# A change to a kernel

A Trainium2 kernel in raw Bass. Each change is traced through the code before it is run; then its result is given, and at the end why.

## The inputs

From the reference program:

~~~python
kernel_name = 'mk_vit_tower_cls_d1_tok_img1024_r4_e984e3'
~~~

The reference program's inputs, by name, type and shape:

~~~text
x: float32 [32, 3, 96, 96]
cls_tok: float32 [1, 1, 256]
L0_tok_W: float32 [256, 768]
L0_tok_b: float32 [256]
L0_tok_class_token: float32 [1, 1, 256]
L0_tok_pos_embedding: float32 [1, 37, 256]
L0_attn_wq_lat: float32 [256, 64]
L0_attn_wk_lat: float32 [256, 64]
L0_attn_wv_lat: float32 [256, 64]
L0_attn_wq_heads: float32 [64, 256]
L0_attn_wk_heads: float32 [64, 256]
L0_attn_wv_heads: float32 [64, 256]
L0_attn_w_proj: float32 [256, 256]
L0_attn_b_proj: float32 [256]
L0_ffn_Win: float32 [256, 64]
L0_ffn_bin_: float32 [64]
L0_ffn_W1: float32 [64, 16]
L0_ffn_b1: float32 [64, 16]
L0_ffn_W2: float32 [64, 16]
L0_ffn_b2: float32 [64]
L0_ffn_Wout: float32 [64, 256]
L0_ffn_bout: float32 [256]
~~~

## The kernel

This version passes the check below. Parts that the changes do not touch are left out, as marked.

~~~python
from contextlib import ExitStack
import concourse.bass as bass
from concourse import mybir
F32 = mybir.dt.float32
BF16 = mybir.dt.bfloat16
ALU = mybir.AluOpType
ACT = mybir.ActivationFunctionType
AX_X = mybir.AxisListType.X
IMAGES = 32
PATCH = 16
GRID = 6
NP = GRID * GRID
T = NP + 2
D = 256
DC = D // 128
KIN = 3 * PATCH * PATCH
KC = KIN // 128
LAT = 64
HEADS = 16
HD = D // HEADS
STRIPS = HEADS // 2
ROWS = 4
M = 64
INNER = 16
KH = INNER // 2
QB = 4
NQ = IMAGES // QB
QT = QB * T
WARM = 11
HALF = QT // 2
S3 = 3
CH = [(0, 3), (3, 3), (6, 2)]
VW = HD + 1
EPS = 1e-5
SCALE = float(HD) ** -0.5
SMALL = {"ident": 128, "causal": T, "parity": 2, "side": 2, "block": STRIPS, "tok_bias": DC, "cls2": 2 * DC,
         "pos0": DC, "pos": DC * NP, "bproj": DC, "bout": DC, "fbin": 1, "fw1": KH, "fb1": KH, "fw2": KH, "fb2": 1}
ATT_W = {"wlat": DC * 3 * LAT, "wqk_heads": D, "wv_heads": D}
FFN_W = {"wproj": DC * D, "win": DC * 2 * M, "wout": D}
def columns(fields, name):
    names = list(fields)
    start = sum(fields[n] for n in names[:names.index(name)])
    return slice(start, start + fields[name])
def build(nc, xT, wT, small_in, att_w_in, ffn_w_in, out):
    with ExitStack() as ctx:
        def sb(name, shape, dt=F32):
            return ctx.enter_context(nc.sbuf_tensor(name, shape, dt))
        def ps(name, shape):
            return ctx.enter_context(nc.psum_tensor(name, shape, F32))
        def sem(name):
            return ctx.enter_context(nc.semaphore(name))
# ... lines 52 to 58 left out
        side = small[:, columns(SMALL, "side")]
# ... lines 60 to 67 left out
        fw1, fb1 = small[:, columns(SMALL, "fw1")], small[:, columns(SMALL, "fb1")]
        fw2, fb2 = small[:, columns(SMALL, "fw2")], small[:, columns(SMALL, "fb2")]
# ... lines 70 to 94 left out
        Kz = sb("Kz", [128, DC, QB, 2, T])
# ... lines 96 to 98 left out
        P = sb("P", [HALF, QB, STRIPS, T])
        PT = sb("PT", [S3 * T, QB, len(CH), 2 * T])
        rsum = sb("rsum", [64 + T, 2, STRIPS * 2])
        y = sb("y", [64 + T, 2, D])
        yT = sb("yT", [128, DC, QB, T])
        h2T = sb("h2T", [128, DC, QT])
        h2_bias = sb("h2_bias", [128, NQ, DC, QT])
        st2 = sb("st2", [HALF, 2, 6])
        mv2 = sb("mv2", [HALF, 2, 2])
        ve2 = sb("ve2", [HALF, 2])
        rstd2 = sb("rstd2", [HALF, 2])
        xn2 = sb("xn2", [HALF, 2, D])
        xn2T = sb("xn2T", [128, DC, QT])
        s = sb("s", [128, QT])
        hid = sb("hid", [128, KH, QT])
        hidw = sb("hidw", [128, KH + 1, QT])
        g = sb("g", [128, QT])
        o = sb("o", [128, DC, QT])
        bank = ps("bank", [128, 8, 512])
        def halves_in(n, width=QT):
            return bank[:, n, 0:DC * width].rearrange("p (c n) -> p c n", c=DC)
        def tiles_in(n):
            return bank[0:HALF, n, :].rearrange("p (t d) -> p t d", t=2)
        def PT_in(n):
            return bank[0:S3 * T, n, 0:2 * len(CH) * 2 * T].rearrange("p (b j n) -> p b j n", b=2, j=len(CH))
        def v_in(n):
            return bank[0:S3 * T, n, :].rearrange("p (b d) -> p b d", b=2)
        def s_in(n):
            return bank[:, n, 0:QT]
        hT1_ps, hT2_ps, h1_ps = halves_in(5, QB * NP), halves_in(0, QB * NP), tiles_in(1)
        scores = bank[0:HALF, 0:ROWS, 0:QB * 2 * T].rearrange("p r (n k) -> p r n k", k=T)
# ... lines 130 to 136 left out
        v_ps = [v_in(6), v_in(7)]
        yT_ps = [bank[:, u, 0:DC * 2 * T].rearrange("p (c t n) -> p c t n", c=DC, t=2) for u in range(2)]
        xnT_ps = halves_in(3)
        q_ps, k_ps = halves_in(4), halves_in(5)
# ... lines 141 to 149 left out
        psum_clear, set_dve, set_pool = sem("psum_clear"), sem("set_dve"), sem("set_pool")
# ... lines 151 to 156 left out
        V_done, V_copied, V_kept = sem("V_done"), sem("V_copied"), sem("V_kept")
        Q_done, Q_kept = sem("Q_done"), sem("Q_kept")
        K_done, K_kept = sem("K_done"), sem("K_kept")
        S_done, max_done, sub_done, exp_done = sem("S_done"), sem("max_done"), sem("sub_done"), sem("exp_done")
        PT_done, PT_kept = sem("PT_done"), sem("PT_kept")
        y_done, rsum_done, y_made = sem("y_done"), sem("rsum_done"), sem("y_made")
        yT_done, yT_kept = sem("yT_done"), sem("yT_kept")
        proj_done, h2T_made, h2_done = sem("proj_done"), sem("h2T_made"), sem("h2_done")
        h_bias_made, h2_bias_made = sem("h_bias_made"), sem("h2_bias_made")
        st2_done, mv2_done, ve2_done, rstd2_done, xn2_made = (
            sem("st2_done"), sem("mv2_done"), sem("ve2_done"), sem("rstd2_done"), sem("xn2_made"))
        xn2T_done, xn2T_kept = sem("xn2T_done"), sem("xn2T_kept")
        s_done, s_kept = sem("s_done"), sem("s_kept")
        hid_made = sem("hid_made")
        affine_made = sem("affine_made")
        hidw_made, g_made = sem("hidw_made"), sem("g_made")
        o_done, o_made, o_out = sem("o_done"), sem("o_made"), sem("o_out")
        x_v = xT.rearrange("q p n -> q p n")
        SET_H = 1 + DC + 2
        SET_DVE = SET_H + 3
        blk = ctx.enter_context(nc.Block())
        def again(n):
            return not isinstance(n, int) or n >= 1
        def steps(eng, step):
            step(0, lambda n: 0 <= n < NQ)
            step(1, lambda n: 0 <= n < NQ)
            with eng.Fori(2, NQ - 2) as q:
                step(q, lambda n: True)
        LAST4, LAST3, LAST2, LAST = NQ - 4, NQ - 3, NQ - 2, NQ - 1
        @blk.sync
        def _(sp):
            sp.dma_start(x_sb[:].rearrange("p k n -> p (k n)"), x_v[0]).then_inc(x_in, 16)
            sp.dma_start(small[:], small_in).then_inc(small_in_sem, 16)
            sp.dma_start(x1_sb[:].rearrange("p k n -> p (k n)"), x_v[1]).then_inc(x1_in, 16)
            sp.dma_start(ffn_w[:], ffn_w_in).then_inc(ffn_w_sem, 16)
            sp.sem_inc(o_out, 16)
            def load(q):
                if isinstance(q, int) and q == 2:
                    sp.wait_ge(hT_done, 2)
                else:
                    sp.wait_ge(hT_done, 2 * q)
                sp.dma_start(x_sb[:].rearrange("p k n -> p (k n)"),
                             x_v[bass.ds(q, 1)].rearrange("a p n -> (a p) n")).then_inc(x_in, 16)
            def store(q):
                sp.wait_ge(o_made, q + 1)
                sp.dma_start(out[bass.ds(q, 1)].rearrange("a p n -> (a p) n"),
                             o[:].rearrange("p c n -> p (c n)")).then_inc(o_out, 16)
            def step(q, have):
                if not isinstance(q, int) or q > 0:
                    load(q + 2)
                if have(q - 2):
                    store(q - 2)
            load(2)
            steps(sp, step)
            for q in (LAST4, LAST3, LAST2, LAST):
                store(q)
            sp.wait_ge(o_out, 16 * (NQ + 1))
        @blk.gpsimd
        def _(pool):
            pool.memset(minus_half[:], -0.5).then_inc(set_pool, 1)
            pool.memset(Vbd[:], 0.0).then_inc(set_pool, 1)
            pool.wait_ge(set_pool, 2)
            pool.wait_ge(small_in_sem, 16)
            for b in range(QB):
                pool.tensor_copy(Vbd[:, b, :, :, HD], block.unsqueeze(2).to_broadcast([S3 * T, STRIPS, 2]))\
                    .then_inc(set_pool, 1)
            def rstd(ve, r, ready, done, n):
                pool.wait_ge(ready, n + 1)
                pool.tensor_tensor(r[:], ve[:], minus_half[:], ALU.pow).then_inc(done, 1)
            def weigh_hidden(q, part):
                rows = slice(part * KH // 2, (part + 1) * KH // 2)
                pool.wait_ge(hid_made, 2 * q + part + 1)
                if again(q) and part == 0:
                    pool.wait_ge(g_made, q)
                pool.tensor_tensor(hidw[:, rows, :], hid[:, rows, :],
                                   fw2[:, rows].unsqueeze(2).to_broadcast([128, KH // 2, QT]), ALU.mult).then_inc(hidw_made, 1)
            def spread_v(q, first_quad=False):
                if not first_quad:
                    pool.wait_ge(y_done, 2 * q)
                for i in range(2):
                    pool.wait_ge(V_copied, 2 * q + i + 1)
                    for b in (2 * i, 2 * i + 1):
                        last = pool.tensor_tensor(
                            Vbd[:, b, :, :, 0:HD], Vc[:, b, :].rearrange("p (s a d) -> p s a d", s=STRIPS, a=2),
                            block.unsqueeze(2).unsqueeze(3).to_broadcast([S3 * T, STRIPS, 2, HD]), ALU.mult)
                last.then_inc(V_kept, 1)
            def add_bproj(q):
                pool.wait_ge(hT_kept, 2 * q + 2)
                pool.tensor_tensor(h_bias[:, bass.ds(q, 1), :, :].rearrange("p a c n -> p (a c) n"),
                                   hT[:].rearrange("p c b t -> p c (b t)"),
                                   bproj.unsqueeze(2).to_broadcast([128, DC, QT]), ALU.add).then_inc(h_bias_made, 1)
            def add_bout(q):
                pool.wait_ge(h2T_made, q + 1)
                pool.tensor_tensor(h2_bias[:, bass.ds(q, 1), :, :].rearrange("p a c n -> p (a c) n"), h2T[:],
                                   boutb.unsqueeze(2).to_broadcast([128, DC, QT]), ALU.add).then_inc(h2_bias_made, 1)
            def rstd1_of(q):
                rstd(ve1, rstd1, ve1_done, rstd1_done, q)
# ... lines 254 to 257 left out
            def step(q, have):
                if have(q + 2):
                    rstd1_of(q + 2)
                    add_bproj(q + 2)
                if have(q - 1):
                    weigh_hidden(q - 1, 0)
                if have(q + 1):
                    spread_v(q + 1)
                rstd(ve2, rstd2, ve2_done, rstd2_done, q)
                add_bout(q)
                if have(q - 1):
                    weigh_hidden(q - 1, 1)
            steps(pool, step)
            weigh_hidden(LAST3, 0)
            spread_v(LAST)
            weigh_hidden(LAST3, 1)
            rstd(ve2, rstd2, ve2_done, rstd2_done, LAST2)
            add_bout(LAST2)
            rstd(ve2, rstd2, ve2_done, rstd2_done, LAST)
            add_bout(LAST)
            weigh_hidden(LAST2, 0)
            weigh_hidden(LAST2, 1)
            weigh_hidden(LAST, 0)
        @blk.scalar
        def _(act):
            for c in range(DC):
                act.dma_start(w_tok[:, c], wT[c]).then_inc(w_tok_in[c], 16)
            act.dma_start(att_w[:], att_w_in).then_inc(att_w_sem, 16)
            act.wait_ge(set_pool, 1)
            act.activation(warm[:], minus_half[0:1, 0:1], ACT.Exp).then_inc(warm_done, 1)
            act.wait_ge(small_in_sem, 16)
            def keep_xnT(q):
                act.wait_ge(xnT_done, q + 1)
                act.activation(xnT[:], xnT_ps, ACT.Copy).then_inc(xnT_kept, 1)
            def keep_lat(q):
                act.wait_ge(lat_done, q + 1)
                if again(q):
                    act.wait_ge(K_done, q)
                    act.wait_ge(V_done, 2 * q)
                act.activation(lat_qk[:], lqk_ps, ACT.Copy).then_inc(lat_kept, 1)
                act.activation(lat_v[:], lv_ps.unsqueeze(2).to_broadcast([LAT, QB, S3, T]), ACT.Copy).then_inc(lat_kept, 1)
            def copy_v(q, i, src):
                if again(q) and i == 0:
                    act.wait_ge(V_kept, q)
                act.wait_ge(V_done, 2 * q + i + 1)
                act.activation(Vc[:, 2 * i:2 * i + 2, :], src, ACT.Copy).then_inc(V_copied, 1)
            def keep_q(q):
                act.wait_ge(Q_done, q + 1)
                if again(q):
                    act.wait_ge(S_done, ROWS * q)
                for a in range(2):
                    act.activation(Qm[:, :, :, a, :].rearrange("p c b t -> p (c b) t"),
                                   q_ps.rearrange("p c (b t) -> p (c b) t", t=T), ACT.Copy,
                                   scale=parity[:, a:a + 1]).then_inc(Q_kept, 1)
            def keep_k(q, src=k_ps):
                act.wait_ge(K_done, q + 1)
                for a in range(2):
                    act.activation(Kz[:, :, :, a, :].rearrange("p c b t -> p (c b) t"),
                                   src.rearrange("p c (b t) -> p (c b) t", t=T), ACT.Copy,
                                   scale=side[:, a:a + 1]).then_inc(K_kept, 1)
            def exponentials(q, r):
                act.wait_ge(sub_done, ROWS * q + r + 1)
                Pr = P[:, :, 2 * r:2 * r + 2, :]
                act.activation(Pr, Pr, ACT.Exp, scale=SCALE).then_inc(exp_done, 1)
            def keep_PT(q, src=PT_ps):
                if again(q):
                    act.wait_ge(y_done, 2 * q)
                for i in range(2):
                    act.wait_ge(PT_done, 2 * q + i + 1)
                    act.activation(PT[:, 2 * i:2 * i + 2, :, :], src[i], ACT.Copy).then_inc(PT_kept, 1)
            def keep_yT(q):
                act.wait_ge(yT_done, q + 1)
                for u in range(2):
                    act.activation(yT[:].rearrange("p c (t u) n -> p c t u n", u=2)[:, :, :, u, :],
                                   yT_ps[u], ACT.Copy).then_inc(yT_kept, 1)
            def keep_xn2T(q, src=xn2T_ps):
                act.wait_ge(xn2T_done, q + 1)
                act.activation(xn2T[:], src, ACT.Copy).then_inc(xn2T_kept, 1)
            def keep_s(q, src=s_ps):
                act.wait_ge(s_done, q + 1)
                if again(q):
                    act.wait_ge(hid_made, 2 * q)
                act.activation(s[:], src, ACT.Identity, bias=fbin[:, 0:1]).then_inc(s_kept, 1)
            def hidden(q, part):
                if part == 0:
                    act.wait_ge(s_kept, q + 1)
                    if again(q):
                        act.wait_ge(hidw_made, 2 * q)
                for k in range(part * KH // 2, (part + 1) * KH // 2):
                    last = act.activation(hid[:, k, :], s[:], ACT.Relu, bias=fb1[:, k:k + 1], scale=fw1[:, k:k + 1])
                last.then_inc(hid_made, 1)
            keep_xnT(0)
            keep_lat(0)
            keep_q(0)
            keep_xnT(1)
            for i in range(2):
                copy_v(0, i, v_ps[i])
            keep_lat(1)
            def step(q, have):
                for r in range(ROWS):
                    exponentials(q, r)
                keep_PT(q)
                if have(q - 1):
                    keep_xn2T(q - 1)
                    keep_s(q - 1)
                    hidden(q - 1, 0)
                if have(q + 1):
                    for i in range(2):
                        copy_v(q + 1, i, v_ps[i])
                keep_yT(q)
                if have(q + 2):
                    keep_xnT(q + 2)
                if have(q + 1):
                    keep_q(q + 1)
                    keep_k(q + 1)
                if have(q - 1):
                    hidden(q - 1, 1)
                if have(q + 2):
                    keep_lat(q + 2)
            steps(act, step)
            exponentials(LAST2, 0)
            keep_q(LAST)
            exponentials(LAST2, 1)
            keep_k(LAST, src=halves_in(7))
            exponentials(LAST2, 2)
            exponentials(LAST2, 3)
            copy_v(LAST, 0, v_in(6))
            keep_PT(LAST2, src=[PT_in(4), PT_in(7)])
            keep_xn2T(LAST3)
            for r in range(ROWS):
                exponentials(LAST, r)
            keep_s(LAST3, src=s_in(7))
            copy_v(LAST, 1, v_in(6))
            hidden(LAST3, 0)
            keep_yT(LAST2)
            keep_PT(LAST, src=[PT_in(3), PT_in(7)])
            hidden(LAST3, 1)
            keep_yT(LAST)
            keep_xn2T(LAST2, src=halves_in(3))
            keep_s(LAST2, src=s_in(7))
            hidden(LAST2, 0)
            keep_xn2T(LAST, src=halves_in(0))
            hidden(LAST2, 1)
            keep_s(LAST, src=s_in(2))
            hidden(LAST, 0)
        @blk.vector
        def _(dve):
            dve.memset(warm_in[:], 0.0).then_inc(warm_set, 1)
            dve.memset(bank[:, 0:2, :], 0.0).then_inc(psum_clear, 1)
            dve.memset(bank[:, 3:5, DC * QT:], 0.0).then_inc(psum_clear, 1)
            dve.memset(rsum[:], 1.0).then_inc(set_dve, 1)
            dve.wait_ge(small_in_sem, 16)
            for c in range(DC):
                dve.tensor_scalar(posb[:, c, :], pos[:, c, :], tok_bias[:, c:c + 1], None, ALU.add).then_inc(set_dve, 1)
            dve.tensor_copy(hT[:, :, :, 0], cls2[:, :, 0].unsqueeze(2).to_broadcast([128, DC, QB])).then_inc(set_dve, 1)
            dve.tensor_tensor(hT[:, :, :, 1], cls2[:, :, 1].unsqueeze(2).to_broadcast([128, DC, QB]),
                              pos0.unsqueeze(2).to_broadcast([128, DC, QB]), ALU.add).then_inc(set_dve, 1)
            dve.wait_ge(set_dve, SET_H)
            def keep_hT(q, src=hT_ps):
                dve.wait_ge(hT_done, 2 * q + 2)
                if again(q):
                    dve.wait_ge(h_done, q)
                    dve.wait_ge(h_bias_made, q)
                for c in range(DC):
                    dve.tensor_tensor(hT[:, c, :, 2:T], src[:, c, :].rearrange("p (b n) -> p b n", b=QB),
                                      posb[:, c, :].unsqueeze(1).to_broadcast([128, QB, NP]), ALU.add).then_inc(hT_kept, 1)
            def stats(src, st, mv, ve, st_done, mv_done, ve_done, n, ready):
                dve.wait_ge(ready, n + 1)
                for t in range(2):
                    dve.bn_stats(st[:, t, :], src[:, t, :]).then_inc(st_done, 1)
                dve.wait_ge(st_done, 2 * n + 2)
                dve.nop(nofuse=True)
                for t in range(2):
                    dve.bn_aggr(mv[:, t, :], st[:, t, :]).then_inc(mv_done, 1)
                dve.wait_ge(mv_done, 2 * n + 2)
                dve.tensor_scalar(ve[:], mv[:, :, 1], EPS, None, ALU.add).then_inc(ve_done, 1)
            def normalize(src, mv, r, dst, r_done, made, n, free):
                dve.wait_ge(r_done, n + 1)
                if again(n):
                    dve.wait_ge(free, n)
                for t in range(2):
                    dve.tensor_scalar(dst[:, t, :], src[:, t, :], mv[:, t, 0:1], r[:, t:t + 1],
                                      ALU.subtract, ALU.mult).then_inc(made, 1)
            def stats1(q, src=h_ps):
                stats(src, st1, mv1, ve1, st1_done, mv1_done, ve1_done, q, h_done)
            def normalize1(q, src=h_ps):
                normalize(src, mv1, rstd1, xn, rstd1_done, xn_made, q, xnT_done)
            def stats2(q, src=h2_ps):
                stats(src, st2, mv2, ve2, st2_done, mv2_done, ve2_done, q, h2_done)
            def normalize2(q, src=h2_ps):
                normalize(src, mv2, rstd2, xn2, rstd2_done, xn2_made, q, xn2T_done)
            def softmax(q):
                if again(q):
                    dve.wait_ge(PT_done, 2 * q)
                def row_max(r):
                    dve.wait_ge(S_done, ROWS * q + r + 1)
                    dve.tensor_reduce(smax[:, r, :], scores[:, r, :, :], AX_X, ALU.max).then_inc(max_done, 1)
                def subtract(r):
                    dve.wait_ge(max_done, ROWS * q + r + 1)
                    dve.tensor_tensor(P[:, :, 2 * r:2 * r + 2, :],
                                      scores[:, r, :, :].rearrange("p (b a) k -> p b a k", b=QB),
                                      smax[:, r, :].rearrange("p (b a) -> p b a", b=QB).unsqueeze(3)
                                      .to_broadcast([HALF, QB, 2, T]), ALU.subtract).then_inc(sub_done, 1)
                row_max(0)
                for r in range(1, ROWS):
                    row_max(r)
                    subtract(r - 1)
                subtract(ROWS - 1)
            def weighted_values(q):
                for t in range(2):
                    dve.wait_ge(y_done, 2 * q + t + 1)
                    for u in range(2):
                        rows = slice(64 * u, 64 * u + T)
                        last = dve.reciprocal(rsum[rows, t, :].rearrange("p (s a) -> p s a", a=2), y_ps[t][rows, :, :, HD])
                    last.then_inc(rsum_done, 1)
                if again(q):
                    dve.wait_ge(yT_done, q)
                for t in range(2):
                    dve.wait_ge(rsum_done, 2 * q + t + 1)
                    dve.tensor_tensor(y[:, t, :].rearrange("p (s a d) -> p s a d", s=STRIPS, a=2),
                                      y_ps[t][:, :, :, 0:HD],
                                      rsum[:, t, :].rearrange("p (s a) -> p s a", a=2).unsqueeze(3)
                                      .to_broadcast([64 + T, STRIPS, 2, HD]), ALU.mult).then_inc(y_made, 1)
            def residual2(q):
                dve.wait_ge(proj_done, q + 1)
                dve.wait_ge(h_bias_made, q + 1)
                if again(q):
                    dve.wait_ge(h2_done, q)
                    dve.wait_ge(h2_bias_made, q)
                dve.tensor_tensor(h2T[:], proj_ps, h_bias[:, bass.ds(q, 1), :, :].rearrange("p a c n -> p (a c) n"),
                                  ALU.add).then_inc(h2T_made, 1)
            def sum_hidden(q):
                dve.wait_ge(hidw_made, 2 * q + 2)
                if again(q):
                    dve.wait_ge(o_done, q)
                dve.tensor_reduce(g[:], hidw[:].rearrange("p k n -> p n k"), AX_X, ALU.add).then_inc(g_made, 1)
            def result(q, src=o_ps):
                dve.wait_ge(o_done, q + 1)
                dve.wait_ge(h2_bias_made, q + 1)
                dve.wait_ge(o_out, 16 * (q + 1))
                dve.tensor_tensor(o[:], src, h2_bias[:, bass.ds(q, 1), :, :].rearrange("p a c n -> p (a c) n"),
                                  ALU.add).then_inc(o_made, 1)
            keep_hT(0)
            dve.tensor_copy(ident_bf[:], ident[0:HALF, 0:HALF]).then_inc(set_dve, 1)
            dve.tensor_copy(causal_bf[:], causal.unsqueeze(1).to_broadcast([HALF, QB * 2, T])).then_inc(set_dve, 1)
            dve.tensor_copy(hidw[:, KH, :], fb2.to_broadcast([128, QT])).then_inc(set_dve, 1)
            stats1(0)
            keep_hT(1, hT1_ps)
            normalize1(0)
            stats1(1, h1_ps)
            normalize1(1, h1_ps)
            keep_hT(2, hT2_ps)
            dve.wait_ge(K_done, 1)
            for a in range(2):
                dve.tensor_scalar(Kz[:, :, :, a, :].rearrange("p c b t -> p (c b) t"),
                                  k_ps.rearrange("p c (b t) -> p (c b) t", t=T), side[:, a:a + 1], None,
                                  ALU.mult).then_inc(K_kept, 1)
            def step(q, have):
                softmax(q)
                if have(q - 1):
                    normalize2(q - 1)
                    keep_hT(q + 2)
                if have(q + 2):
                    stats1(q + 2)
                weighted_values(q)
                if have(q + 2):
                    normalize1(q + 2)
                if have(q - 2):
                    sum_hidden(q - 2)
                    result(q - 2)
                residual2(q)
                stats2(q)
            def hidden_and_weigh(q):
                dve.wait_ge(s_kept, q + 1)
                dve.wait_ge(hidw_made, 2 * q)
                for k in range(KH // 2, KH):
                    dve.tensor_scalar(hid[:, k, :], s[:], fw1[:, k:k + 1], fb1[:, k:k + 1],
                                      ALU.mult, ALU.add).then_inc(affine_made, 1)
                dve.wait_ge(affine_made, KH // 2)
                rows = slice(KH // 2, KH)
                dve.scalar_tensor_tensor(hidw[:, rows, :], hid[:, rows, :], 0.0,
                                         fw2[:, rows].unsqueeze(2).to_broadcast([128, KH // 2, QT]),
                                         ALU.max, ALU.mult).then_inc(hidw_made, 1)
            steps(dve, step)
            softmax(LAST2)
            normalize2(LAST3)
            sum_hidden(LAST4)
            softmax(LAST)
            weighted_values(LAST2)
            result(LAST4)
            residual2(LAST2)
            weighted_values(LAST)
            stats2(LAST2, src=tiles_in(2))
            residual2(LAST)
            normalize2(LAST2, src=tiles_in(2))
            stats2(LAST)
            sum_hidden(LAST3)
            normalize2(LAST)
            result(LAST3, src=halves_in(4))
            sum_hidden(LAST2)
            hidden_and_weigh(LAST)
            result(LAST2, src=halves_in(1))
            sum_hidden(LAST)
            result(LAST, src=halves_in(6))
        @blk.tensor
        def _(pe):
            mm = pe.matmul
            pe.wait_ge(warm_set, 1)
            for _ in range(WARM):
                mm(bank[:, 7, :], warm_in[:, 0:128], warm_in[:], start=True, stop=True)
            def patches(q, c, src=x_sb, dst=hT_ps, ks=range(KC)):
                for k in ks:
                    last = mm(dst[:, c, :], w_tok[:, c, k, :], src[:, k, :], start=(k == 0), stop=(k == KC - 1))
                if KC - 1 in ks:
                    last.then_inc(hT_done, 1)
            def token_major(q, dst=h_ps):
                pe.wait_ge(hT_kept, 2 * q + 2)
                for t in range(2):
                    for c in range(DC):
                        last = pe.transpose(dst[:, t, c * 128:(c + 1) * 128],
                                            hT[:, c, 2 * t:2 * t + 2, :].rearrange("p b t -> p (b t)"), ident[:])
                last.then_inc(h_done, 1)
            def xn_transposes(q):
                for t in range(2):
                    pe.wait_ge(xn_made, 2 * q + t + 1)
                    for c in range(DC):
                        last = pe.transpose(xnT_ps[:, c, t * HALF:(t + 1) * HALF], xn[:, t, c * 128:(c + 1) * 128],
                                            ident[0:HALF, 0:HALF])
                last.then_inc(xnT_done, 1)
            def latents(q):
                pe.wait_ge(xnT_kept, q + 1)
                for c in range(DC):
                    mm(lqk_ps, wlat[:, c, 0:2 * LAT], xnT[:, c, :], start=(c == 0), stop=(c == DC - 1))
                for c in range(DC):
                    last = mm(lv_ps.rearrange("p b t -> p (b t)"), wlat[:, c, 2 * LAT:3 * LAT], xnT[:, c, :],
                              start=(c == 0), stop=(c == DC - 1))
                last.then_inc(lat_done, 1)
            def values(q, i, dst):
                pe.wait_ge(lat_kept, 2 * q + 2)
                for b in range(2):
                    last = mm(dst[:, b, :], lat_v[:, 2 * i + b, :, :].rearrange("p s t -> p (s t)"), wvh[:],
                              start=True, stop=True)
                last.then_inc(V_done, 1)
            def queries_keys(q, k_dst=k_ps):
                pe.wait_ge(lat_kept, 2 * q + 2)
                for c in range(DC):
                    last = mm(q_ps[:, c, :], wqk_heads[0:LAT, c * 128:(c + 1) * 128],
                              lat_qk[0:LAT, :], start=True, stop=True)
                last.then_inc(Q_done, 1)
                for c in range(DC):
                    last = mm(k_dst[:, c, :], wqk_heads[LAT:128, c * 128:(c + 1) * 128],
                              lat_qk[LAT:128, :], start=True, stop=True)
                last.then_inc(K_done, 1)
            def all_scores(q):
                pe.wait_ge(Q_kept, 2 * q + 2)
                pe.wait_ge(K_kept, 2 * q + 2)
                for r in range(ROWS):
                    mm(scores[:, r, :, :].rearrange("p n k -> p (n k)"), ident_bf[:],
                       causal_bf[:].rearrange("p n k -> p (n k)"), start=True, stop=False, skip_group_check=True)
                for c in range(DC):
                    for b in range(QB):
                        for half in range(2):
                            r = 2 * c + half
                            rows = slice(64 * half, 64 * half + 64)
                            last = mm(scores[:, r, 2 * b:2 * b + 2, :].rearrange("p a k -> p (a k)"),
                                      Qm[rows, c, b, :, :].rearrange("p a t -> p (a t)"),
                                      Kz[rows, c, b, :, :].rearrange("p a t -> p (a t)"),
                                      start=False, stop=(b == QB - 1), skip_group_check=True)
                            if b == QB - 1:
                                last.then_inc(S_done, 1)
            def p_transposes(q, dst=PT_ps):
                pe.wait_ge(exp_done, ROWS * (q + 1))
                for i in range(2):
                    for b in range(2):
                        for j, (s0, n) in enumerate(CH):
                            last = pe.transpose(dst[i][0:n * T, b, j, :],
                                                P[:, 2 * i + b, s0:s0 + n, :].rearrange("p s k -> p (s k)"),
                                                ident[0:HALF, 0:HALF])
                    last.then_inc(PT_done, 1)
            def attend(q, t):
                if t == 0:
                    pe.wait_ge(V_kept, q + 1)
                pe.wait_ge(PT_kept, 2 * q + t + 1)
                for j, (s0, n) in enumerate(CH):
                    for a in range(2):
                        for u in range(2):
                            b = 2 * t + u
                            last = mm(y_ps[t][64 * u:64 * u + T, s0:s0 + n, a, :],
                                      PT[0:n * T, b, j, a * T:(a + 1) * T], Vbd[0:n * T, b, s0:s0 + n, a, :],
                                      start=True, stop=True)
                last.then_inc(y_done, 1)
            def y_transposes(q):
                pe.wait_ge(y_made, 2 * q + 2)
                pe.nop(nofuse=True)
                for t in range(2):
                    for c in range(DC):
                        for u in range(2):
                            last = pe.transpose(yT_ps[u][:, c, t, :], y[64 * u:64 * u + T, t, c * 128:(c + 1) * 128],
                                                ident[64 * u:64 * u + T, 64 * u:64 * u + T])
                last.then_inc(yT_done, 1)
            def project(q):
                pe.wait_ge(yT_kept, 2 * q + 2)
                for c in range(DC):
                    for k in range(DC):
                        last = mm(proj_ps[:, c, :], wproj[:, k, c * 128:(c + 1) * 128],
                                  yT[:, k, :, :].rearrange("p b t -> p (b t)"), start=(k == 0), stop=(k == DC - 1))
                last.then_inc(proj_done, 1)
            def h2_transposes(q, dst=h2_ps):
                pe.wait_ge(h2T_made, q + 1)
                for t in range(2):
                    for c in range(DC):
                        last = pe.transpose(dst[:, t, c * 128:(c + 1) * 128], h2T[:, c, t * HALF:(t + 1) * HALF], ident[:])
                last.then_inc(h2_done, 1)
            def xn2_transposes(q, dst=xn2T_ps):
                pe.wait_ge(xn2_made, 2 * q + 2)
                for t in range(2):
                    for c in range(DC):
                        last = pe.transpose(dst[:, c, t * HALF:(t + 1) * HALF], xn2[:, t, c * 128:(c + 1) * 128],
                                            ident[0:HALF, 0:HALF])
                last.then_inc(xn2T_done, 1)
            def ffn_in_product(q, dst=s_ps):
                pe.wait_ge(xn2T_kept, q + 1)
                for c in range(DC):
                    last = mm(dst, win[:, c, :], xn2T[:, c, :], start=(c == 0), stop=(c == DC - 1))
                last.then_inc(s_done, 1)
            def ffn_out_product(q, dst=o_ps):
                pe.wait_ge(g_made, q + 1)
                for c in range(DC):
                    last = mm(dst[:, c, :], wout[:, c * 128:(c + 1) * 128], g[:], start=True, stop=True)
                last.then_inc(o_done, 1)
            first_half, second_half = range(KC // 2), range(KC // 2, KC)
            pe.wait_ge(psum_clear, 2)
# ... lines 690 to 703 left out
            latents(0)
            patches(2, 1, dst=hT2_ps)
            queries_keys(0)
            xn_transposes(1)
            values(0, 0, v_ps[0])
            pe.wait_ge(set_dve, SET_DVE)
            pe.wait_ge(hT_kept, 6)
            pe.wait_ge(xnT_kept, 2)
            all_scores(0)
            values(0, 1, v_ps[1])
            pe.wait_ge(V_copied, 2)
            latents(1)
            pe.wait_ge(ffn_w_sem, 16)
            def step(q, have):
                if not isinstance(q, int) or q > 0:
                    pe.wait_ge(x_in, 16 * (q + 2))
                    for c in range(DC):
                        patches(q + 2, c)
                p_transposes(q)
                if have(q - 1):
                    xn2_transposes(q - 1)
                token_major(q + 2)
                attend(q, 0)
                if have(q - 1):
                    pe.wait_ge(xn2T_kept, q)
                attend(q, 1)
                if have(q - 1):
                    ffn_in_product(q - 1)
                for i in range(2):
                    values(q + 1, i, v_ps[i])
                y_transposes(q)
                if have(q - 1):
                    pe.wait_ge(s_kept, q)
                xn_transposes(q + 2)
                queries_keys(q + 1)
                if have(q - 2):
                    ffn_out_product(q - 2)
                pe.wait_ge(V_copied, 2 * q + 4)
                project(q)
                latents(q + 2)
                pe.wait_ge(K_kept, 2 * q + 4)
                h2_transposes(q)
                if have(q - 2):
                    pe.wait_ge(o_made, q - 1)
                all_scores(q + 1)
            steps(pe, step)
            queries_keys(LAST, k_dst=halves_in(7))
            values(LAST, 0, v_in(6))
            pe.wait_ge(Q_kept, 2 * NQ)
            pe.wait_ge(K_kept, 2 * NQ)
            p_transposes(LAST2, dst=[PT_in(4), PT_in(7)])
            xn2_transposes(LAST3)
            all_scores(LAST)
            pe.wait_ge(PT_kept, 2 * LAST)
            ffn_in_product(LAST3, dst=s_in(7))
            attend(LAST2, 0)
            attend(LAST2, 1)
            pe.wait_ge(V_copied, 2 * LAST + 1)
            values(LAST, 1, v_in(6))
            pe.wait_ge(exp_done, ROWS * NQ)
            y_transposes(LAST2)
            ffn_out_product(LAST4)
            pe.wait_ge(s_kept, LAST3 + 1)
            p_transposes(LAST, dst=[PT_in(3), PT_in(7)])
            pe.wait_ge(V_copied, 2 * NQ)
            project(LAST2)
            attend(LAST, 0)
            attend(LAST, 1)
            pe.wait_ge(o_made, LAST4 + 1)
            h2_transposes(LAST2, dst=tiles_in(2))
            y_transposes(LAST)
            project(LAST)
            xn2_transposes(LAST2, dst=halves_in(3))
            h2_transposes(LAST)
            ffn_in_product(LAST2, dst=s_in(7))
            ffn_out_product(LAST3, dst=halves_in(4))
            xn2_transposes(LAST, dst=halves_in(0))
            ffn_in_product(LAST, dst=s_in(2))
            ffn_out_product(LAST2, dst=halves_in(1))
            ffn_out_product(LAST, dst=halves_in(6))
def kernel(**inputs):
    import numpy as np
    import concourse.bacc as bacc
    from concourse.bass_utils import run_bass_kernel_spmd as run
    a = {k: np.ascontiguousarray(v) for k, v in inputs.items()}
    def halves(v):
        return v.reshape(DC, 128, -1).transpose(1, 0, 2)
# ... lines 791 to 793 left out
    def pack(fields, parts):
        box = np.zeros((128, sum(fields.values())), np.float32)
        for name in fields:
            v = parts[name].reshape(parts[name].shape[0], -1)
            box[:v.shape[0], columns(fields, name)] = v
        return box
    def inner(v):
        return v.reshape(M, 2, KH).transpose(1, 0, 2).reshape(128, KH)
    key, row, part = np.arange(T), np.arange(HALF) % T, np.arange(128)[:, None]
# ... lines 803 to 839 left out
    for name, v in arrays.items():
        v = np.ascontiguousarray(v)
        feed["in_" + name] = v
        aps.append(nc.dram_tensor("in_" + name, v.shape, F32, kind="ExternalInput").ap())
    out = nc.dram_tensor("out", (NQ, 128, DC * QT), F32, kind="ExternalOutput").ap()
# ... lines 845 to 849 left out
~~~

## The check

Each version is built for the chip and then run in the instruction-level simulator with its race detector on. The run must end, and the outputs must be finite and agree with the reference within bounds. A version can fail by a data race, a semaphore race, a deadlock, NaN or inf, wrong values, a read of memory that it has not written, or a refusal by the build. The simulator fills memory that was never written with NaN and refuses most reads of bytes that still belong to an earlier tile. The race detector takes semaphore waits and drains, with what follows from them, as order. Queue order serves between TensorE's matmuls and transposes, except in the row-tile case below; on another engine it does not order a compute instruction's write after an earlier compute instruction's read, whatever the distance. It also counts as data races, when nothing orders them, two engines on one PSUM bank and 32-partition quadrant, reads included; two matmuls from different row tiles of one tiling mode into one bank and quadrant; and two Pool instructions in which different Q7 cores both read or both write the same 16 partitions, the cores being counted from each operand's start partition. A wait on an engine's compute instruction covers its earlier compute instructions. Most reads of SBUF or PSUM bytes last written under another tensor's name are refused, padding included.

## Change 1, to the kernel above

~~~diff
--- before.py
+++ after.py
@@ -26,6 +26,7 @@
 QB = 4
 NQ = IMAGES // QB
 QT = QB * T
+HALVINGS = 3
 WARM = 11
 HALF = QT // 2
 S3 = 3
@@ -112,6 +113,8 @@
         s = sb("s", [128, QT])
         hid = sb("hid", [128, KH, QT])
         hidw = sb("hidw", [128, KH + 1, QT])
+        hid_last = sb("hid_last", [128, KH, QT])
+        hidw_last = sb("hidw_last", [128, KH + 1, QT])
         g = sb("g", [128, QT])
         o = sb("o", [128, DC, QT])
         bank = ps("bank", [128, 8, 512])
@@ -169,11 +172,12 @@
         s_done, s_kept = sem("s_done"), sem("s_kept")
         hid_made = sem("hid_made")
         affine_made = sem("affine_made")
+        halved = sem("halved")
         hidw_made, g_made = sem("hidw_made"), sem("g_made")
         o_done, o_made, o_out = sem("o_done"), sem("o_made"), sem("o_out")
         x_v = xT.rearrange("q p n -> q p n")
         SET_H = 1 + DC + 2
-        SET_DVE = SET_H + 3
+        SET_DVE = SET_H + 4
         blk = ctx.enter_context(nc.Block())
         def again(n):
             return not isinstance(n, int) or n >= 1
@@ -223,12 +227,12 @@
             def rstd(ve, r, ready, done, n):
                 pool.wait_ge(ready, n + 1)
                 pool.tensor_tensor(r[:], ve[:], minus_half[:], ALU.pow).then_inc(done, 1)
-            def weigh_hidden(q, part):
+            def weigh_hidden(q, part, src=hid, dst=hidw):
                 rows = slice(part * KH // 2, (part + 1) * KH // 2)
                 pool.wait_ge(hid_made, 2 * q + part + 1)
-                if again(q) and part == 0:
+                if again(q) and part == 0 and dst is hidw:
                     pool.wait_ge(g_made, q)
-                pool.tensor_tensor(hidw[:, rows, :], hid[:, rows, :],
+                pool.tensor_tensor(dst[:, rows, :], src[:, rows, :],
                                    fw2[:, rows].unsqueeze(2).to_broadcast([128, KH // 2, QT]), ALU.mult).then_inc(hidw_made, 1)
             def spread_v(q, first_quad=False):
                 if not first_quad:
@@ -267,17 +271,29 @@
                 add_bout(q)
                 if have(q - 1):
                     weigh_hidden(q - 1, 1)
+            def sum_hidden(q):
+                pool.wait_ge(hidw_made, 2 * q + 2)
+                pool.wait_ge(o_done, q)
+                for i in range(HALVINGS):
+                    rows = KH >> (i + 1)
+                    if i > 0:
+                        pool.wait_ge(halved, i)
+                    pool.tensor_tensor(hidw[:, 0:rows, :], hidw[:, 0:rows, :], hidw[:, rows:2 * rows, :],
+                                       ALU.add).then_inc(halved, 1)
+                pool.wait_ge(halved, HALVINGS)
+                pool.tensor_tensor(g[:], hidw[:, 0, :], hidw[:, KH, :], ALU.add).then_inc(g_made, 1)
             steps(pool, step)
+            spread_v(LAST)
             weigh_hidden(LAST3, 0)
-            spread_v(LAST)
             weigh_hidden(LAST3, 1)
+            sum_hidden(LAST3)
             rstd(ve2, rstd2, ve2_done, rstd2_done, LAST2)
             add_bout(LAST2)
             rstd(ve2, rstd2, ve2_done, rstd2_done, LAST)
             add_bout(LAST)
             weigh_hidden(LAST2, 0)
             weigh_hidden(LAST2, 1)
-            weigh_hidden(LAST, 0)
+            weigh_hidden(LAST, 0, src=hid_last, dst=hidw_last)
         @blk.scalar
         def _(act):
             for c in range(DC):
@@ -309,11 +325,11 @@
                     act.activation(Qm[:, :, :, a, :].rearrange("p c b t -> p (c b) t"),
                                    q_ps.rearrange("p c (b t) -> p (c b) t", t=T), ACT.Copy,
                                    scale=parity[:, a:a + 1]).then_inc(Q_kept, 1)
-            def keep_k(q, src=k_ps):
+            def keep_k(q):
                 act.wait_ge(K_done, q + 1)
                 for a in range(2):
                     act.activation(Kz[:, :, :, a, :].rearrange("p c b t -> p (c b) t"),
-                                   src.rearrange("p c (b t) -> p (c b) t", t=T), ACT.Copy,
+                                   k_ps.rearrange("p c (b t) -> p (c b) t", t=T), ACT.Copy,
                                    scale=side[:, a:a + 1]).then_inc(K_kept, 1)
             def exponentials(q, r):
                 act.wait_ge(sub_done, ROWS * q + r + 1)
@@ -338,24 +354,28 @@
                 if again(q):
                     act.wait_ge(hid_made, 2 * q)
                 act.activation(s[:], src, ACT.Identity, bias=fbin[:, 0:1]).then_inc(s_kept, 1)
-            def hidden(q, part):
+            def hidden(q, part, dst=hid):
                 if part == 0:
                     act.wait_ge(s_kept, q + 1)
-                    if again(q):
+                    if again(q) and dst is hid:
                         act.wait_ge(hidw_made, 2 * q)
                 for k in range(part * KH // 2, (part + 1) * KH // 2):
-                    last = act.activation(hid[:, k, :], s[:], ACT.Relu, bias=fb1[:, k:k + 1], scale=fw1[:, k:k + 1])
+                    last = act.activation(dst[:, k, :], s[:], ACT.Relu, bias=fb1[:, k:k + 1], scale=fw1[:, k:k + 1])
                 last.then_inc(hid_made, 1)
             keep_xnT(0)
             keep_lat(0)
             keep_q(0)
             keep_xnT(1)
-            for i in range(2):
-                copy_v(0, i, v_ps[i])
+            copy_v(0, 0, v_ps[0])
+            exponentials(0, 0)
+            copy_v(0, 1, v_in(5))
+            for r in range(1, ROWS):
+                exponentials(0, r)
             keep_lat(1)
             def step(q, have):
-                for r in range(ROWS):
-                    exponentials(q, r)
+                if not isinstance(q, int) or q > 0:
+                    for r in range(ROWS):
+                        exponentials(q, r)
                 keep_PT(q)
                 if have(q - 1):
                     keep_xn2T(q - 1)
@@ -378,19 +398,18 @@
             exponentials(LAST2, 0)
             keep_q(LAST)
             exponentials(LAST2, 1)
-            keep_k(LAST, src=halves_in(7))
             exponentials(LAST2, 2)
             exponentials(LAST2, 3)
             copy_v(LAST, 0, v_in(6))
+            copy_v(LAST, 1, v_in(1))
             keep_PT(LAST2, src=[PT_in(4), PT_in(7)])
             keep_xn2T(LAST3)
             for r in range(ROWS):
                 exponentials(LAST, r)
             keep_s(LAST3, src=s_in(7))
-            copy_v(LAST, 1, v_in(6))
+            keep_PT(LAST, src=[PT_in(3), PT_in(6)])
+            keep_yT(LAST2)
             hidden(LAST3, 0)
-            keep_yT(LAST2)
-            keep_PT(LAST, src=[PT_in(3), PT_in(7)])
             hidden(LAST3, 1)
             keep_yT(LAST)
             keep_xn2T(LAST2, src=halves_in(3))
@@ -399,7 +418,7 @@
             keep_xn2T(LAST, src=halves_in(0))
             hidden(LAST2, 1)
             keep_s(LAST, src=s_in(2))
-            hidden(LAST, 0)
+            hidden(LAST, 0, dst=hid_last)
         @blk.vector
         def _(dve):
             dve.memset(warm_in[:], 0.0).then_inc(warm_set, 1)
@@ -486,32 +505,35 @@
                     dve.wait_ge(h2_bias_made, q)
                 dve.tensor_tensor(h2T[:], proj_ps, h_bias[:, bass.ds(q, 1), :, :].rearrange("p a c n -> p (a c) n"),
                                   ALU.add).then_inc(h2T_made, 1)
-            def sum_hidden(q):
+            def sum_hidden(q, src=hidw):
                 dve.wait_ge(hidw_made, 2 * q + 2)
                 if again(q):
                     dve.wait_ge(o_done, q)
-                dve.tensor_reduce(g[:], hidw[:].rearrange("p k n -> p n k"), AX_X, ALU.add).then_inc(g_made, 1)
+                dve.tensor_reduce(g[:], src[:].rearrange("p k n -> p n k"), AX_X, ALU.add).then_inc(g_made, 1)
             def result(q, src=o_ps):
                 dve.wait_ge(o_done, q + 1)
                 dve.wait_ge(h2_bias_made, q + 1)
                 dve.wait_ge(o_out, 16 * (q + 1))
                 dve.tensor_tensor(o[:], src, h2_bias[:, bass.ds(q, 1), :, :].rearrange("p a c n -> p (a c) n"),
                                   ALU.add).then_inc(o_made, 1)
+            def keep_k(q, src):
+                dve.wait_ge(K_done, q + 1)
+                for a in range(2):
+                    dve.tensor_scalar(Kz[:, :, :, a, :].rearrange("p c b t -> p (c b) t"),
+                                      src.rearrange("p c (b t) -> p (c b) t", t=T), side[:, a:a + 1], None,
+                                      ALU.mult).then_inc(K_kept, 1)
             keep_hT(0)
             dve.tensor_copy(ident_bf[:], ident[0:HALF, 0:HALF]).then_inc(set_dve, 1)
             dve.tensor_copy(causal_bf[:], causal.unsqueeze(1).to_broadcast([HALF, QB * 2, T])).then_inc(set_dve, 1)
-            dve.tensor_copy(hidw[:, KH, :], fb2.to_broadcast([128, QT])).then_inc(set_dve, 1)
+            for values in (hidw, hidw_last):
+                dve.tensor_copy(values[:, KH, :], fb2.to_broadcast([128, QT])).then_inc(set_dve, 1)
             stats1(0)
             keep_hT(1, hT1_ps)
             normalize1(0)
             stats1(1, h1_ps)
             normalize1(1, h1_ps)
             keep_hT(2, hT2_ps)
-            dve.wait_ge(K_done, 1)
-            for a in range(2):
-                dve.tensor_scalar(Kz[:, :, :, a, :].rearrange("p c b t -> p (c b) t"),
-                                  k_ps.rearrange("p c (b t) -> p (c b) t", t=T), side[:, a:a + 1], None,
-                                  ALU.mult).then_inc(K_kept, 1)
+            keep_k(0, k_ps)
             def step(q, have):
                 softmax(q)
                 if have(q - 1):
@@ -529,35 +551,34 @@
                 stats2(q)
             def hidden_and_weigh(q):
                 dve.wait_ge(s_kept, q + 1)
-                dve.wait_ge(hidw_made, 2 * q)
                 for k in range(KH // 2, KH):
-                    dve.tensor_scalar(hid[:, k, :], s[:], fw1[:, k:k + 1], fb1[:, k:k + 1],
+                    dve.tensor_scalar(hid_last[:, k, :], s[:], fw1[:, k:k + 1], fb1[:, k:k + 1],
                                       ALU.mult, ALU.add).then_inc(affine_made, 1)
                 dve.wait_ge(affine_made, KH // 2)
                 rows = slice(KH // 2, KH)
-                dve.scalar_tensor_tensor(hidw[:, rows, :], hid[:, rows, :], 0.0,
+                dve.scalar_tensor_tensor(hidw_last[:, rows, :], hid_last[:, rows, :], 0.0,
                                          fw2[:, rows].unsqueeze(2).to_broadcast([128, KH // 2, QT]),
                                          ALU.max, ALU.mult).then_inc(hidw_made, 1)
             steps(dve, step)
             softmax(LAST2)
+            keep_k(LAST, halves_in(7))
             normalize2(LAST3)
             sum_hidden(LAST4)
             softmax(LAST)
             weighted_values(LAST2)
             result(LAST4)
+            weighted_values(LAST)
             residual2(LAST2)
-            weighted_values(LAST)
             stats2(LAST2, src=tiles_in(2))
             residual2(LAST)
             normalize2(LAST2, src=tiles_in(2))
             stats2(LAST)
-            sum_hidden(LAST3)
+            result(LAST3, src=halves_in(4))
             normalize2(LAST)
-            result(LAST3, src=halves_in(4))
+            hidden_and_weigh(LAST)
             sum_hidden(LAST2)
-            hidden_and_weigh(LAST)
+            sum_hidden(LAST, src=hidw_last)
             result(LAST2, src=halves_in(1))
-            sum_hidden(LAST)
             result(LAST, src=halves_in(6))
         @blk.tensor
         def _(pe):
@@ -710,9 +731,10 @@
             pe.wait_ge(hT_kept, 6)
             pe.wait_ge(xnT_kept, 2)
             all_scores(0)
-            values(0, 1, v_ps[1])
-            pe.wait_ge(V_copied, 2)
+            values(0, 1, v_in(5))
             latents(1)
+            pe.wait_ge(sub_done, 3)
+            token_major(2)
             pe.wait_ge(ffn_w_sem, 16)
             def step(q, have):
                 if not isinstance(q, int) or q > 0:
@@ -722,7 +744,8 @@
                 p_transposes(q)
                 if have(q - 1):
                     xn2_transposes(q - 1)
-                token_major(q + 2)
+                if not isinstance(q, int) or q > 0:
+                    token_major(q + 2)
                 attend(q, 0)
                 if have(q - 1):
                     pe.wait_ge(xn2T_kept, q)
@@ -749,34 +772,33 @@
             steps(pe, step)
             queries_keys(LAST, k_dst=halves_in(7))
             values(LAST, 0, v_in(6))
+            pe.wait_ge(sub_done, ROWS * LAST2 + 2)
+            values(LAST, 1, v_in(1))
             pe.wait_ge(Q_kept, 2 * NQ)
             pe.wait_ge(K_kept, 2 * NQ)
             p_transposes(LAST2, dst=[PT_in(4), PT_in(7)])
             xn2_transposes(LAST3)
+            pe.wait_ge(V_copied, 2 * NQ)
             all_scores(LAST)
-            pe.wait_ge(PT_kept, 2 * LAST)
+            attend(LAST2, 0)
+            pe.wait_ge(xn2T_kept, LAST3 + 1)
+            attend(LAST2, 1)
             ffn_in_product(LAST3, dst=s_in(7))
-            attend(LAST2, 0)
-            attend(LAST2, 1)
-            pe.wait_ge(V_copied, 2 * LAST + 1)
-            values(LAST, 1, v_in(6))
-            pe.wait_ge(exp_done, ROWS * NQ)
+            pe.wait_ge(sub_done, ROWS * LAST + 3)
+            ffn_out_product(LAST4)
+            p_transposes(LAST, dst=[PT_in(3), PT_in(6)])
             y_transposes(LAST2)
-            ffn_out_product(LAST4)
-            pe.wait_ge(s_kept, LAST3 + 1)
-            p_transposes(LAST, dst=[PT_in(3), PT_in(7)])
-            pe.wait_ge(V_copied, 2 * NQ)
-            project(LAST2)
             attend(LAST, 0)
             attend(LAST, 1)
+            project(LAST2)
+            y_transposes(LAST)
             pe.wait_ge(o_made, LAST4 + 1)
             h2_transposes(LAST2, dst=tiles_in(2))
-            y_transposes(LAST)
             project(LAST)
+            h2_transposes(LAST)
+            ffn_out_product(LAST3, dst=halves_in(4))
             xn2_transposes(LAST2, dst=halves_in(3))
-            h2_transposes(LAST)
             ffn_in_product(LAST2, dst=s_in(7))
-            ffn_out_product(LAST3, dst=halves_in(4))
             xn2_transposes(LAST, dst=halves_in(0))
             ffn_in_product(LAST, dst=s_in(2))
             ffn_out_product(LAST2, dst=halves_in(1))
~~~

### Trace

1. Hunks in order.
 - Constant `HALVINGS = 3`; SBUF `hid_last`, `hidw_last`; semaphore `halved`; `SET_DVE` becomes `SET_H + 4`.
 - Pool: `weigh_hidden` takes src/dst and drops the `g_made` wait for `hidw_last`; new `sum_hidden` writes `hidw` and `g`; the tail is reordered and the last weighing goes to `hidw_last`.
 - ACT: `keep_k` loses src; `hidden` takes dst. The prologue interleaves exponentials(0, r) with copy_v and reads bank 5; step 0 skips the exponentials. In the tail keep_k moves away, copy_v(LAST, 1) reads bank 1, keep_PT(LAST) reads banks 3 and 6, and the last hidden goes to `hid_last`.
 - DVE: `sum_hidden` takes src; keep_k is used twice; fb2 is copied twice. `hidden_and_weigh` uses the `_last` buffers and loses `dve.wait_ge(hidw_made, 2 * q)`. The tail is reordered and sum_hidden(LAST3) leaves.
 - PE: values(0, 1) to bank 5, the `V_copied` wait removed, token_major(2) hoisted behind sub_done 3, tail reordered with new banks and waits.

2. Counts. NQ = 8, so LAST4..LAST = 4, 5, 6, 7. SET_H = 1 + 2 + 2 = 5 and SET_DVE = 9. DVE increments: memset 1, posb 2, hT 2, ident_bf, causal_bf, two fb2 copies = 9. That matches. Row KH of both weighted buffers is written before PE passes 9, so long before any sum. Growth is 8·152·4 + 9·152·4 = 10336 bytes per partition; the full total cannot be formed (kernel lines left out).

3. Prologue banks. Does values(0, 1) into bank 5 hit k_ps? all_scores(0) first waits `K_kept` 2, and DVE's keep_k(0) is the reader of bank 5. The next writer of bank 5, attend(0, 1), waits `PT_kept` 2, which ACT gives after copy_v(0, 1). Closed. The banks of lqk_ps, lv_ps and h_ps are in omitted lines. The removed `V_copied` 2 wait stood in front of latents(1); values(0, 0) is in bank 6, and values(0, 1) no longer uses 7. Sharing with latents cannot be told from the print. token_major(2) waits sub_done 3, which frees banks 0 to 2 of scores and fits an h_ps in bank 2.

4. Prologue progress. ACT exponentials(0, 0) waits sub_done 1, from softmax(0), from all_scores(0), which precedes values(0, 1) on PE and needs nothing later from ACT. token_major(2) needs hT_kept 6, already waited on. No cycle. h_done 3 still precedes stats1(2).

5. keep_k(LAST) on DVE. PE's last step waits `K_kept` 14 before queries_keys(7) raises K_done to 8, so DVE's two increments run 14 to 16 after ACT's. all_scores(6) precedes K_done 8 on PE, so `Kz` is free. p_transposes(6) into bank 7 waits K_kept 16. Closed.

6. Bank 1 and V. `sub_done >= 26` means rows 0 and 1 of quad 6 are subtracted, so values(7, 1) may write bank 1; `V_copied >= 16` precedes all_scores(7). PT(7) uses bank 6 after that same wait and bank 3 after exp_done 32. ffn_in_product(5) into bank 7 follows attend(6, 1), which waits PT_kept 14. These hold.

7. Later tail. y_transposes(6) waits y_made 14 and follows exp_done 32, so banks 0 and 1 are free. y_transposes(7) follows project(6), which waits yT_kept 14. project(7) follows h2_transposes(6), which waits h2T_made 7. residual2(6) comes after weighted_values(7) on DVE, and PE issues attend(7, ·) before it needs h2T_made 7: no cycle. xn2_transposes(6) into bank 3 follows PT_kept 15 through attend(7, 0).

8. Pool sum_hidden(5). It waits hidw_made 12 and o_done 5. The three trips add rows 4-7 to 0-3, 2-3 to 0-1, 1 to 0, with halved waits 1, 2, then 3 before the g add. Both operands are SBUF, legal on Pool. Is `g_made` raised by two engines unordered? o_done 5 implies ffn_out_product(4) saw g_made 5, so Pool takes it to 6; DVE's sum_hidden(6) waits o_done 6, whose product waited for g_made 6. Ordered. weigh_hidden(6, 0) waits g_made 6 before rewriting `hidw`. Closed.

9. `hidw_made` in the last two quads. Incrementers: Pool weigh(6, 0), giving 13; Pool weigh(6, 1), giving 14; Pool weigh(7, 0); and DVE's `scalar_tensor_tensor` in hidden_and_weigh(7). Formerly DVE waited `hidw_made >= 14` before its increment, so the 14 could only be Pool's. That line is gone. What remains is `dve.wait_ge(s_kept, q + 1)` = 8 and affine_made 4.

10. Does s_kept 8 imply Pool finished weigh(6, 1)? keep_s(7) waits s_done 8 and hid_made 14. hid_made 14 is ACT's hidden(6, 1), which is what weigh(6, 1) starts from, not its completion. s_done 8 comes through ffn_in_product(7), xn2T_kept 8, xn2_made 16, rstd2_done 8; Pool issues rstd(7) before weigh(6, 0). PE's order adds ffn_out_product(5), that is g_made 6, also before weigh(6, 0). Nothing in the chain waits on hidw_made 13 or 14.

11. The consequence. DVE now runs hidden_and_weigh(7), then sum_hidden(6): `dve.wait_ge(hidw_made, 2 * q + 2)` = 14, default src `hidw`. With Pool at 13 (weigh(6, 0) done) and DVE's increment landed, the count is 14 while weigh(6, 1) may still be writing `hidw` rows 4 to 7. The other wait, o_done 6, is only ffn_out_product(5) and adds no order with weigh(6, 1). So different increments can meet the wait for 14. If DVE's counts early, the reduce also reads rows 4 to 7 unordered with Pool's write.

12. Might other increments confuse it further? Pool weigh(7, 0) follows weigh(6, 1) on its own queue, harmless once both precede it. sum_hidden(7) waits 16, which needs all increments. ACT's hidden(6, 0) waits 12, met before s_kept 8 can exist. Only the wait for 14 is ambiguous, but on every schedule DVE's increment stands unordered with Pool's.

13. Weighing. Banks, `Kz`, `g_made`, `set_dve` and progress close where printed. The separate `_last` buffers remove the memory hazard the deleted wait guarded, but not its counting role. The fault is structural: a wait for hidw_made 14 that Pool's or DVE's increment can meet. The data race on `hidw` rows 4 to 7 follows from it and ranks second. Forecast: a semaphore race.

Verdict before the run: it fails with a semaphore race (chance of passing: 6 in 100).

### Result

The version failed with a semaphore race.

~~~text
SemaphoreRace: DVE (I-952) waits for semaphore $159 hidw_made >= 14, which can be met by Pool (I-249) (incremented it to 13), Pool (I-251) (incremented it to 14) and also by Pool (I-249) (incremented it to 13), DVE (I-950) (incremented it to 15): on hardware the wait may pass after either.
~~~

## Trying a fix

Steps 9 to 11 found this. The message's wait for `hidw_made >= 14` is DVE's in `sum_hidden(LAST2)`; its 13 and 14 are Pool's weighings of quad 6, and DVE I-950 is the `scalar_tensor_tensor`. DVE's increment needs Pool's 14 before it, a count the separate buffers cannot supply.

~~~diff
--- before.py
+++ after.py
@@ -556,4 +556,5 @@
                                       ALU.mult, ALU.add).then_inc(affine_made, 1)
                 dve.wait_ge(affine_made, KH // 2)
+                dve.wait_ge(hidw_made, 2 * q)
                 rows = slice(KH // 2, KH)
                 dve.scalar_tensor_tensor(hidw_last[:, rows, :], hid_last[:, rows, :], 0.0,
~~~

DVE now passes 14 before it raises `hidw_made`, so both waits for 14 count Pool's increments alone. Pool's weighing of quad 7 follows its 13 and 14 in its own queue, and `sum_hidden(LAST)` needs all 16. The affine rows still run ahead of the wait. No cycle arises: Pool's 14 needs ACT's `hid_made` 14, which precedes `s_kept` 8. The remaining risk is a hidden bank clash, since several PSUM assignments stand in left-out lines. Chance of passing: 88 in 100.

The patched version passed the check.

The pass bears out that the fault goes once DVE's increment of `hidw_made` follows Pool's 14. A wait of its own is one way to get that order; `sum_hidden(LAST2)` ahead of `hidden_and_weigh(LAST)`, as in the kernel above, gives it too. The patch cures the fault, in the simulator; the patched version was not run on a chip. It restores the deleted wait lower down, so the affine rows keep their freedom, while the `scalar_tensor_tensor` gives up its overlap with Pool's last product of quad 6. No bank clash showed; no run tested the other hunks alone. No other printed place needs mending.

## Why change 1 failed

The deciding rule comes from the message: a wait for a count may not be satisfiable by different sets of increments. An increment that the wait does not count is safe when it is ordered after the wait, or after the increments that the wait counts. Before the change, `sum_hidden(LAST2)` stood ahead of `hidden_and_weigh(LAST)` on DVE, so its wait for 14 came before DVE's increment, and `dve.wait_ge(hidw_made, 2 * q)` only repeated that wait. The change both moved the sum behind the increment and deleted the wait; it took the two together to lose the order.

A chip can be harmed too (not run): the code lets `tensor_reduce` read `hidw` rows 4 to 7 before Pool's second product has landed, which gives a wrong `g`.

The trace in hindsight. The forecast was right. Steps 9 to 11 decided it, and they hold. Steps 9 and 13 credit the old order to the deleted wait alone; they miss that the old place of `sum_hidden(LAST2)` gave the same order, for the count and for the memory, so step 13's picture of that wait as the guard is not right for the old code. The recounts hold: 9 for `SET_DVE`, 10336 bytes, 26 for `sub_done`, and 16 increments of `hidw_made` in all. Step 3 rests partly on left-out lines: the banks of the latents and of `h_ps`, where "fits an h_ps in bank 2" is a guess; the patched version's pass settles that doubt for the simulator. The second fault, the unordered read of `hidw` rows 4 to 7, is absent from the patched version, since its wait for 14 can be met by Pool's increments alone.

To carry over. When work moves to a separate buffer and a wait is deleted because the memory hazard is gone, or when a wait is moved behind a second engine's increment of a shared semaphore, check what still orders that increment after the wait or after the increments it counts, and recount every later wait on the semaphore.
